# A change to a kernel

A Trainium2 kernel in raw Bass. Each change is traced through the code before it is run; then its result is given, and at the end why.

## The inputs

The reference program's inputs, by name, type and shape:

~~~text
L0_attn_x: float32 [1, 2048, 128]
L0_attn_w_down_q: float32 [64, 128]
L0_attn_w_down_kv: float32 [64, 128]
L0_attn_w_up_q: float32 [1024, 64]
L0_attn_w_up_k: float32 [1024, 64]
L0_attn_w_up_v: float32 [1024, 64]
L0_attn_w_out: float32 [128, 1024]
L0_attn_ln_scale: float32 [128]
L0_attn_ln_bias: float32 [128]
L0_ffn_Wg: float32 [16, 128]
L0_ffn_W1: float32 [16, 128, 128]
L0_ffn_b1: float32 [16, 128]
L0_ffn_W2: float32 [16, 128, 128]
L0_ffn_b2: float32 [16, 128]
L0_ffn_W3: float32 [16, 128, 128]
L0_ffn_b3: float32 [16, 128]
L1_attn_W_dkv: float32 [128, 32]
L1_attn_W_uk: float32 [32, 512]
L1_attn_W_uv: float32 [32, 512]
L1_attn_W_dq: float32 [128, 64]
L1_attn_W_uq: float32 [64, 512]
L1_attn_W_qr: float32 [64, 256]
L1_attn_W_kr: float32 [128, 32]
L1_attn_W_out: float32 [512, 128]
L1_attn_idx_wq: float32 [128, 256]
L1_attn_idx_wk: float32 [128, 64]
L1_attn_idx_w: float32 [4]
L1_attn_raw_delta: float32 [16]
L1_ffn_t_emb: float32 [4, 128]
L1_ffn_sw1: float32 [128, 256]
L1_ffn_sb1: float32 [256]
L1_ffn_sw3: float32 [128, 256]
L1_ffn_sb3: float32 [256]
L1_ffn_sw2: float32 [256, 128]
L1_ffn_sb2: float32 [128]
L1_ffn_w1: float32 [8, 128, 128]
L1_ffn_b1: float32 [8, 128]
L1_ffn_w2: float32 [8, 128, 128]
L1_ffn_b2: float32 [8, 128]
~~~

## The kernel

This version passes the check below. Parts that the changes do not touch are left out, as marked.

~~~python
import math
from contextlib import ExitStack
import numpy as np
import concourse.bass as bass
from concourse import mybir
F32 = mybir.dt.float32
F16 = mybir.dt.float16
BF16 = mybir.dt.bfloat16
U16 = mybir.dt.uint16
U32 = mybir.dt.uint32
ALU = mybir.AluOpType
ACT = mybir.ActivationFunctionType
# ... lines 13 to 37 left out
FAR = KTS - LW
# ... lines 39 to 239 left out
def aux_units():
# ... lines 241 to 250 left out
    return sorted(plan, key=lambda w: w[0])
# ... lines 252 to 257 left out
def heads(nc, dram, x, keep):
    with ExitStack() as ctx:
# ... lines 260 to 293 left out
        with nc.Block() as block:
            @block.gpsimd
            def _(pool):
# ... lines 297 to 321 left out
                for _, kind, n in sorted(work):
# ... lines 323 to 331 left out
            def _(act):
# ... lines 333 to 367 left out
                for _, kind, n in sorted(work):
# ... lines 369 to 377 left out
            def _(dve):
                def empty(kind, arg):
# ... lines 380 to 397 left out
                    elif kind == "v":
                        h, half = arg
                        if h >= 2:
                            dve.wait_ge(probs_used, (h - 1) * STEPS)
                        tiles = slice(8 * half, 8 * half + 8)
                        rows = bank.rearrange("p (t d) -> p t d", d=DH0)
                        dve.tensor_copy(v[h % 2][:, tiles, 0:DH0], rows).then_inc(v_own, 1)
                        dve.wait_ge(v_own, 2 * h + half + 1)
# ... lines 406 to 437 left out
                for _, _, kind, arg in sorted(work, key=lambda w: w[:2]):
# ... lines 439 to 445 left out
            def _(pe):
                def fill(kind, arg):
# ... lines 448 to 460 left out
                    elif kind == "v":
                        h, half = arg
                        if h == 2 and half == 0:
                            pe.wait_ge(weight_ready, len(WEIGHTS))
                        for t in range(8):
                            tok = (8 * half + t) * P
# ... lines 467 to 587 left out
DOWN_LAG = 3
def layer0_experts(nc, dram, x, ident, early, early_in):
    with ExitStack() as ctx:
# ... lines 591 to 640 left out
        with nc.Block() as block:
# ... lines 642 to 811 left out
            @block.tensor
            def _(pe):
                def stay_warm(out, count):
                    for _ in range(count):
                        pe.matmul(out[:], ident[:], ident[:].unsqueeze(1).broadcast_to([P, CH // P, P]), start=True,
                                  stop=True)
                stay_warm(up[0], WARM_LN)
                for c in range(NCH):
                    pe.wait_ge(normed, c + 1)
                    if c >= 2:
                        pe.wait_ge(xnT_ready, c - 1)
                    for j in range(4):
                        ins = pe.transpose(bank[c % 2][:, j * P:(j + 1) * P], xn[:, 4 * c + j, :], ident[:])
                    ins.then_inc(xnT_full, 1)
                pe.wait_ge(xnT_ready, NCH)
                pe.wait_ge(small_in, SMALL * 16)
                for t in range(NT):
                    ins = pe.matmul(bank[0][:, t * E0:(t + 1) * E0], xnT[:, t * P:(t + 1) * P], wg[:], start=True,
                                    stop=True)
                ins.then_inc(logits, 1)
                def turn_gates(c):
                    if c == 0:
                        pe.wait_ge(gated, 1)
                        stay_warm(bank[0], WARM_GATE)
                        pe.wait_ge(chosen_ready, 1)
                    elif c >= 2:
                        pe.wait_ge(weT_ready, c - 1)
                    for j in range(4):
                        ins = pe.transpose(bank[c % 2][0:E0, j * P:(j + 1) * P], s[:, 4 * c + j, :], ident[:])
                    ins.then_inc(weT_full, 1)
                def output_biases(c):
                    pe.wait_ge(weT_ready, NCH)
                    if c >= 2:
                        pe.wait_ge(bias_added, c - 1)
                    for j in range(4):
                        ins = pe.matmul(bank[c % 2][:, j * P:(j + 1) * P], weT[:, (4 * c + j) * P:(4 * c + j + 1) * P],
                                        b2[:], start=True, stop=True)
                    ins.then_inc(bias_full, 1)
                def put_down(n, c, m):
                    pe.wait_ge(lo_ready, n + 1)
                    if not known(n, 2):
                        pe.wait_ge(down_added, n - 1)
                    for j in range(4):
                        tokens, out = slice(j * P, (j + 1) * P), down[c % 2][:, j, :]
                        pe.matmul(out, hid_hi[c][:, tokens], w_hi[m][:, 2, :], start=True, stop=False)
                        pe.matmul(out, hid_hi[c][:, tokens], w_lo[m][:, 2, :], start=False, stop=False)
                        ins = pe.matmul(out, hid_lo[c][:, tokens], w_hi[m][:, 2, :], start=False, stop=True)
                    ins.then_inc(down_full, 1)
                def expert(e, m, ahead):
                    pe.wait_ge(w_lo_ready, e + 1)
                    for c in range(NCH):
                        n = e * NCH + c
                        cols = slice(c * CH, (c + 1) * CH)
                        if known(n, BIAS_AT + TURNED_AT) and n >= BIAS_AT:
                            for i in range(NCH // TURNED_AT):
                                turn_gates((n - BIAS_AT) * NCH // TURNED_AT + i)
                        elif known(n, BIAS_AT + TURNED_AT + NCH) and n >= BIAS_AT:
                            output_biases(n - BIAS_AT - TURNED_AT)
                        if not known(n, 2):
                            pe.wait_ge(hid_ready, n - 1)
                        for j, out in ((0, up[c % 2]), (1, gate[c % 2])):
                            pe.matmul(out[:], w_hi[m][:, j, :], xn_hi[:, cols], start=True, stop=False)
                            pe.matmul(out[:], w_hi[m][:, j, :], xn_lo[:, cols], start=False, stop=False)
                            ins = pe.matmul(out[:], w_lo[m][:, j, :], xn_hi[:, cols], start=False, stop=True)
                        ins.then_inc(up_full, 1)
                        if not known(n, DOWN_LAG):
                            before = (c - DOWN_LAG) % NCH
                            put_down(n - DOWN_LAG, before, m if c >= DOWN_LAG else (m - 1) % RING0)
                pe.wait_ge(xn_lo_ready, NCH)
                every_expert(pe, expert)
                for c in range(NCH - DOWN_LAG, NCH):
                    put_down((E0 - 1) * NCH + c, c, RING0 - 1)
KW = CKV + ROPE1
BESIDE = slice(KW, KW + CKV)
QW = 2 * ROPE1 + CKV
NQ = H1 * ROPE1
GROUP = 16
NG = P // GROUP
HALF = NG // 2
WIN = KTS
# ... lines 892 to 897 stand in the diff
FIRST_ROWS = T // 2
FIRST_JOB = 14
PACED_JOBS = 34
TOP_OPS = 3 * (FAR // 8)
ANGLES = ("cos_q", "sin_q", "cos_near", "sin_near")
def window(t, g):
    return max(t * P + GROUP * (g + 1) - WIN, 0)
def index_width(t):
    return KTS if t == 0 else t * P + P - LW
def early_weights(early):
    used = 0
    def part(rows, *dims):
        nonlocal used
        ap = early[0:rows, used:used + math.prod(dims)]
        used += math.prod(dims)
        return ap if len(dims) == 1 else ap.rearrange("p (h c) -> p h c", h=dims[0])
    return (part(P, KW), part(P, P), part(P, NIDX * P), part(DH1, H1, CQ), part(DH1, H1, CKV), part(DH1, H1, CKV),
            part(DH1, H1, D), part(CQ, H1, ROPE1 + CKV), part(CQ, D))
EARLY_WEIGHTS = ("wkvr", "widxk", "widxq", "wuq", "wuk", "wuv", "a1_wo", "wqr", "wdqT")
EARLY_LOADS = len(EARLY_WEIGHTS)
def rotate(eng, own, dst, mu, cos, sin, turned, swapped):
    own.mark(eng.tensor_tensor(turned, mu, cos, ALU.mult))
    lo, hi = slice(0, HALF1), slice(HALF1, ROPE1)
    last = lambda ap, cols: ap[(slice(None),) * (ap.ndim - 1) + (cols,)]
    own.mark(eng.tensor_tensor(last(swapped, lo), last(mu, hi), last(sin, lo), ALU.mult))
    own.mark(eng.tensor_tensor(last(swapped, hi), last(mu, lo), last(sin, hi), ALU.mult))
    own.wait()
    return eng.tensor_tensor(dst, turned, swapped, ALU.add)
def projections1(nc, dram, x, ident, keep):
    with ExitStack() as ctx:
        sb, ps, sem = allocators(nc, ctx)
        xnT = sb("a1_xnT", [P, T], F32)
        wkvr, widxk, widxq, wuq, wuk, wuv, wo, wqq, wdqT = early_weights(keep["space"])
        space = keep["space"]
        wq_all = space[:, 2 * T:2 * T + CH]
        mu_k, key_e = (space[:, 2 * T + i * CH:2 * T + (i + 1) * CH].rearrange("p (t r) -> p t r", t=NT)
                       for i in (1, 2))
        e = sb("softplus_e", [P, NT, H1, ROPE1], F32)
        u = sb("softplus_u", [P, NT, H1, ROPE1], F32)
        key_u = sb("softplus_key_u", [P, NT, ROPE1], F32)
        cos_k = sb("cos_k", [P, NT, ROPE1], F32)
        sin_k = sb("sin_k", [P, NT, ROPE1], F32)
        xn = u[:].rearrange("p t h r -> p t (h r)")[:, :, 0:D]
        near_key = keep["far"][RING - 1][:, 0:NT, :]
        last_e = e[:, NT - SOFT:].rearrange("p t h r -> p (t h r)")
        first_index = [last_e[:, P * t * (t + 1) // 2:P * t * (t + 1) // 2 + index_width(t)] for t in range(EARLY)]
        widest = index_width(EARLY - 1)
        first_relu = [keep["space"][:, 2 * T - (h + 1) * widest:2 * T - h * widest] for h in range(2)]
        first_relu.append(sb("first_relu", [P, widest], F32))
        first_top = sb("first_top", [P, 8], F32)
        first_place = sb("first_place", [P, FAR], U32)
        work = norm_work(sb, "2")
        bank = [ps(f"a1_bank{i}", [P, CH], F32) for i in range(4)]
        first_bank = [ps(f"first_bank{i}", [P, CH], F32) for i in range(2)]
        first_full, first_relued, first_scaled, first_summed = (sem("first_" + n) for n in (
            "full", "relued", "scaled", "summed"))
        far, placeT, place_ready, far_in, angle, angles_in, queries_ready, rows_ready, table_out = (
            keep[n] for n in ("far", "placeT", "place_ready", "far_in", "angle", "angles_in", "queries_ready",
                              "rows_ready", "table_out"))
        (w_in, var, std, own_sem, normed, full, free, abs_ready, e_ready, u_ready, ln_ready,
         near_ready, hi_ready, low_free, mu_ready) = (sem("a1_" + n) for n in (
             "w_in", "var", "std", "own", "normed", "full", "free", "abs_ready", "e_ready",
             "u_ready", "ln_ready", "near_ready", "hi_ready", "low_free", "mu_ready"))
        rows, QN, near, nout, qi, ki_hi, ki_lo = (
            keep[n] for n in ("rows", "queries", "near_keys", "nout", "qi", "ki_hi", "ki_lo"))
        in_order = lambda ap: ap.rearrange("p (t i b) -> p t b i", t=NCH, b=P // FAR)
        as_read = lambda ap: ap.rearrange("p (t b i) -> p t b i", t=NCH, b=P // FAR)
        loads = [(keep["idx_w"], "idx_w"), (keep["cap0"], "cap0"), (keep["cap"], "cap"), (cos_k, "cos_k"), (sin_k, "sin_k"),
                 (keep["mask"], "mask"), (keep["unit"], "unit"), (keep["cos_far"], "cos_far"),
                 (keep["sin_far"], "sin_far")]
        later = [i for i in range(NIDX * NCH) if i % NCH]
        queries = lambda lo, hi: [("q", t) for t in range(lo, hi)]
        jobs = [("wqq", 0), ("nout", 0), ("nout", 1), ("xnT", 0), ("ki", 0), ("qi", 0), ("xnT", 1), ("qi", NCH),
                ("kv", 0), ("qi", 2 * NCH), ("qi", 3 * NCH), ("xnT", 2), ("wall", 0), ("xnT", 3), ("kv", 1), ("ki", 1)]
        jobs += queries(0, 5) + [("ki", 2)] + queries(5, 9) + [("ki", 3)] + queries(9, NT)
        jobs += [("qi", i) for i in later] + [("near", c) for c in range(NCH)]
        by_vector = lambda kind, i: kind in ("ki", "qi")
        free_no = {j: n + 1 for n, j in enumerate(j for j in jobs if not by_vector(*j))}
        low_no = {j: n + 1 for n, j in enumerate(j for j in jobs if by_vector(*j))}
        scores = lambda t: [("score", t, h) for h in range(NIDX)]
        after = {
            ("kv", 0): [("begin", 0)],
            ("qi", 3 * NCH): [("finish", 0)],
            ("xnT", 2): scores(0) + [("rank", 0)],
            ("xnT", 3): scores(1),
            ("kv", 1): [("begin", 1)],
# ... lines 984 to 998 left out
        with nc.Block() as block:
# ... lines 1000 to 1013 left out
            def _(pool):
                pool.wait_ge(table_out[0], 16)
                for t, i in gather_list()[:FIRST_GATHERS]:
                    if i == 0:
                        pool.wait_ge(place_ready, t + 1)
                    n = FIRST_JOB + (i + (gathers(0) if t else 0)) * PACED_JOBS // FIRST_GATHERS
                    pool.wait_ge(full, n)
                    pool.indirect_dma_start(far[t][:, i, :], None, keep["table"][0:FIRST_ROWS, :],
                                            bass.IndirectOffsetOnAxis(ap=place_of(placeT, t, i), axis=0)
                                            ).then_inc(far_in[t][i // 16], 16)
# ... lines 1024 to 1162 left out
            def _(pe):
                def fill(n):
                    kind, i = jobs[n]
                    b = bank[n % 4]
                    before = jobs[n - 4] if n >= 4 else None
                    if before in free_no:
                        pe.wait_ge(free, free_no[before])
                    if before in low_no:
                        pe.wait_ge(low_free, low_no[before])
# ... lines 1172 to 1222 left out
PLACES = 6
PER = 4
UNITS = {t: 4 if t < 10 else 1 for t in range(3, NT)}
MADE = sorted(UNITS)
# ... lines 1227 to 1256 left out
def selected_schedule(slot, ranking):
    j = slot - A_SLOT
    group = lambda kind, j: [(kind, j // NG, j % NG)] if 0 <= j < NT * NG else []
    before = [w[1:] for w in ranking.get(slot - 1, []) if w[0] == "idx"]
    t, c, y = j // NG, (j + 1) // NG - 1, (j + 1) // NG - 2
    sums = {2: [("p", c, 0)], 3: [("p", c, 2)], 4: [("ctx", c, 0)], 6: [("p", c, 1)], 7: [("p", c, 3), ("ctx", c, 1)]}
    work = [("relu", *w) for w in before]
# ... lines 1264 to 1273 left out
    work += [("sum", *w) for w in before]
# ... lines 1275 to 1299 left out
def gather_list():
    return [(t, i) for t in range(NT) for i in range(gathers(t) - made(t))]
def place_of(placeT, t, i):
    column = FAR - gathers(t) + i
    return placeT[t % PLACES][:, column:column + 1]
def landed(t, half):
    each = lambda s: 16 if not half else 16 - made(s) if s else 0
    return 16 * sum(each(s) for s in range(t % RING, t + 1, RING))
def keys_no(t, half):
    return 2 * t + half if t else 1
def index_chunks(t):
    return [(lo, min(lo + CH, index_width(t))) for lo in range(0, index_width(t), CH)]
def selected_attention(nc, dram, x, ident, keep):
    with ExitStack() as ctx:
# ... lines 1314 to 1322 left out
        placeT, far, place_ready, far_in = (keep[n] for n in ("placeT", "far", "place_ready", "far_in"))
# ... lines 1324 to 1333 left out
        split = spare[:, 0:SPLIT * 2 * KW].rearrange("p (t k) -> p t k", t=SPLIT)
        placeB = spare[:, SPLIT * 2 * KW:SPLIT * 2 * KW + P * max(made(t) for t in MADE)]
        biggest = sb("biggest", [P, NG], F32)
        den = sb("a1_den", [P, NG], F32)
        score = [ps(f"a1_score{i}", [P, CH], F32) for i in range(3)]
        turn = [ps(f"a1_turn{i}", [P, CH], F32) for i in range(2)]
        idx = [ps(f"a1_idx{i}", [P, CH], F32) for i in range(2)]
        ctxp = ps("a1_ctx", [P, CH], F32)[BESIDE, :]
        (idx_full, relu_ready, summed, own_sem, keys_ready, turn_full, turn_free, score_full, first_ready,
         shift_ready, exp_ready, den_ready, normed, ctx_full, ctx_copied) = (sem("a1_" + n) for n in (
             "idx_full", "relu_ready", "summed", "own2", "keys_ready", "turn_full", "turn_free",
             "score_full", "first_ready", "shift_ready", "exp_ready", "den_ready", "normed_p", "ctx_full", "ctx_copied"))
        value_in, y_added, q_copied = (sem(n) for n in ("value_in", "y_added", "q_copied"))
        place16_ready, key_id_in, high_ready, split_ready, place_out, placeB_in, hot_ready, hot_used = (sem("a1_" + n) for n in (
            "place16_ready", "key_id_in", "high_ready", "split_ready", "place_out", "placeB_in", "hot_ready", "hot_used"))
        sums_done = lambda n: n - (n + NIDX - 1) // NIDX
        ranking = index_schedule()
        schedule = [w for slot in range(A_SLOT + (NT + 1) * NG) for w in selected_schedule(slot, ranking)]
        TURNS = ("q", "far", "make", "p", "y")
        order = [w for w in schedule if w[0] in TURNS]
        turn_no = {w: n + 1 for n, w in enumerate(order)}
        free_no = {w: n + 1 for n, w in enumerate(w for w in order if w[0] != "y")}
        idx_no = {w: n + 1 for n, w in enumerate(w for w in schedule if w[0] == "idx")}
        rotations = [w for w in schedule if w[0] in ("keys", "spin")]
        hots = [(t, k, kt) for t in MADE for k in range(UNITS[t]) for kt in range(t + 1)]
        hot_no = {h: n + 1 for n, h in enumerate(hots)}
        inner_no = {h: n + 1 for n, h in enumerate(h for h in hots if h[2] < h[0])}
        def ring_of(t):
            return NIDX * (2 if t > MADE[0] else 1)
        def hot_tile(t, k, kt):
            e = (k * (t + 1) + kt) % ring_of(t)
            return qi[:, e % NIDX, (e // NIDX) * CH:(e // NIDX + 1) * CH]
        def wait_used(eng, t, k, kt):
            if kt < t:
                eng.wait_ge(hot_used, inner_no[t, k, kt])
            else:
                eng.wait_ge(turn_full, turn_no["make", t, k])
        def paced(t, i):
            done = FIRST_GATHERS - gathers(0) if t == 1 else 0
            first, last = {1: (0, 4), 2: (4, 12), 3: (12, 18)}.get(t, (NG * (t - 2), NG * (t - 1)))
            turns = [sum(w[0] in TURNS for slot in range(A_SLOT + j) for w in selected_schedule(slot, ranking))
                     for j in (first, last)]
            return turns[0] + (turns[1] - turns[0]) * (i - done) // ((gathers(t) - made(t)) - done) + 1
        with nc.Block() as block:
            @block.sync
            def _(sp):
                def angles(k):
                    sp.wait_ge(queries_ready, 2 * (k - 1))
                    for j, n in enumerate(ANGLES):
                        sp.dma_start(angle[k % 2][:, j], dram[n][:, SPIN * k:SPIN * k + SPIN, :]
                                     ).then_inc(angles_in[k % 2], 16)
                def spread_places(t):
                    n, b = MADE.index(t), P // 32
                    out = dram["places"][n:n + 1, 0:made(t) * P]
                    sp.wait_ge(place16_ready, n + 1)
                    for k in range(b):
                        sp.dma_start(out[0].rearrange("(i b r) -> b i r", i=made(t), b=b)[k],
                                     place16[n % PLACES][32 * (k + 1) - made(t):32 * (k + 1), :]).then_inc(place_out, 16)
                    sp.wait_ge(place_out, (n + 1) * b * 16)
                    if n == 0:
                        sp.wait_ge(turn_free, free_no["q", 2, 3])
                    else:
                        sp.wait_ge(hot_ready, hot_no[t, 0, 0] - 1)
                    sp.dma_start(placeB[:, 0:made(t) * P], out.broadcast_to([P, made(t) * P])).then_inc(placeB_in, 16)
                sp.dma_start(key_id[:], dram["key_id"]).then_inc(key_id_in, 16)
                for t in range(NT):
                    sp.wait_ge(turn_free, free_no["q", t, 1])
                    sp.dma_start(qT[t % 2][KW:2 * KW, 1], qT[t % 2][0:KW, 1]).then_inc(q_copied, 16)
                    if t >= 2:
                        sp.wait_ge(ctx_full, 2 * (t - 1))
                    for g in range(NG):
                        sp.dma_start(value[t % 2][:, g, :], keep["table"][window(t, g):window(t, g) + WIN, 0:CKV]
                                     ).then_inc(value_in, 16)
                    if t + 1 in UNITS:
                        spread_places(t + 1)
                    if t % SPIN and 2 + t // SPIN < NT // SPIN:
                        angles(2 + t // SPIN)
                sp.wait_ge(summed, sums_done(len(idx_no)))
                for ap, name in zip(shared_weights(space), SHARED_WEIGHTS):
                    sp.dma_start(ap, dram[name]).then_inc(ahead["shared_in"], 16)
# ... lines 1414 to 1426 stand in the diff
            @block.scalar
            def _(act):
                def empty_turn(kind, t, i):
                    n = turn_no[kind, t, i]
                    src = turn[n % 2]
                    act.wait_ge(turn_full, n)
                    if kind == "q":
                        if t >= 2:
                            act.wait_ge(score_full, (t - 1) * NG)
                        half = slice(4 * (i % 2), 4 * (i % 2) + 4)
                        ins = act.activation(qT[t % 2][0:KW, 1 - i // 2, :, :, half].rearrange("k i a h -> k h (i a)"),
                                             src[0:KW, :].rearrange("k (h q) -> k h q", h=4), ACT.Copy)
                    elif kind == "far":
                        if NPAIR * t + i >= 2:
                            act.wait_ge(score_full, 2 * (NPAIR * t + i - 1))
                        ins = act.activation(farT[:, i % 2, :, :], src[:].rearrange("k (i l) -> k i l", i=4), ACT.Copy)
                    elif kind == "make":
                        if i == 0:
                            if t >= RING:
                                act.wait_ge(ctx_full, 2 * (t - RING + 1))
                        first = FAR - made(t) + PER * i
                        ins = act.activation(far[t % RING][:, first:first + PER, :],
                                             src[:, 0:PER * KW].rearrange("p (i k) -> p i k", i=PER), ACT.Copy)
                    elif kind == "p":
                        if t >= 1:
                            act.wait_ge(ctx_full, 2 * (t - 1) + i % 2 + 1)
                        keys = slice(0, P if i // 2 else WIN)
                        ins = act.activation(probsT[keys, i // 2, HALF * (i % 2):HALF * (i % 2) + HALF, :],
                                             src[keys, :].rearrange("p (g l) -> p g l", g=HALF), ACT.Copy)
                    ins.then_inc(turn_free, 1)
                def normed_ahead(part):
                    if part == 0:
                        act.wait_ge(ahead["var"], 1)
                        act.activation(ahead["norm"][3][:], ahead["norm"][2][:], ACT.Sqrt).then_inc(ahead["std"], 1)
                    elif part >= 3:
                        c = part - 3
                        act.wait_ge(ahead["full"], c + 1)
                        if c == 0:
                            act.wait_ge(place_ready, NT)
                        act.activation(by_class(index[1], c), idx[c % 2][:].rearrange("p (j r) -> p r j", r=E1), ACT.Copy
                                       ).then_inc(ahead["copied"], 1)
                for kind, t, i in schedule:
                    if (kind, t, i) == SPLIT_AFTER:
                        act.wait_ge(turn_full, turn_no["q", 1, 3])
                        act.activation(split[:, :, 0:KW], rows[:, 0:SPLIT, :], ACT.Copy).then_inc(high_ready, 1)
                    if kind in TURNS and kind != "y":
                        empty_turn(kind, t, i)
                    elif kind == "ahead":
                        normed_ahead(t)
                    elif kind == "relu":
                        n = idx_no["idx", t, i]
                        lo, hi = index_chunks(t)[i // NIDX]
                        act.wait_ge(idx_full, n)
                        h, values = i % NIDX, index[t % 2][:, lo:hi]
                        if h and n > NIDX:
                            act.wait_ge(summed, sums_done(n - NIDX))
                        elif h == 0 and t >= 2 and i == 0:
                            act.wait_ge(place_ready, t - 1)
                        act.activation(relu[h - 1][:, 0:hi - lo] if h else values, idx[n % 2][:, 0:hi - lo], ACT.Relu
                                       ).then_inc(relu_ready, 1)
                        if h == 0:
                            act.wait_ge(relu_ready, n)
                            act.activation(values, values, ACT.Copy, scale=keep["idx_w"][:, 0:1]
                                           ).then_inc(first_ready, 1)
                    elif kind == "exp":
                        n = t * NG + i
                        act.wait_ge(shift_ready, n + 1)
                        if t >= 1 and i % HALF == 0:
                            act.wait_ge(turn_full, turn_no["p", t - 1, 2 + i // HALF])
                        act.activation(probs[:, i, :], score[n % 3][:, 0:SC], ACT.Exp, bias=biggest[:, i:i + 1],
                                       accum_out=den[:, i:i + 1]).then_inc(exp_ready, 1)
                    elif kind == "norm":
                        row = probs[:, i, :]
                        act.wait_ge(den_ready, t * NG + i + 1)
                        act.activation(row, row, ACT.Copy, scale=den[:, i:i + 1]).then_inc(normed, 1)
                    elif kind == "ctx":
                        act.wait_ge(ctx_full, 2 * t + i + 1)
                        if t >= 1:
                            act.wait_ge(turn_full, turn_no["y", t - 1, 0])
                        half = slice(i * P // 2, (i + 1) * P // 2)
                        act.activation(ctxT[:, :, half], ctxp.rearrange("c (q h) -> c h q", h=H1), ACT.Copy
                                       ).then_inc(ctx_copied, 1)
            @block.vector
            def _(dve):
                own = Order(dve, own_sem)
                def rank(t, i):
# ... lines 1513 to 1528 left out
                    else:
                        own.wait()
                        if t >= PLACES:
                            before = t - PLACES
                            for half in range(2):
                                dve.wait_ge(far_in[before % RING][half], landed(before, half))
# ... lines 1535 to 1583 left out
                for kind, t, i in schedule:
# ... lines 1585 to 1609 left out
                    elif kind == "keys":
                        m = t % RING
                        dve.wait_ge(far_in[m][i], landed(t, i))
# ... lines 1613 to 1647 left out
            def _(pe):
# ... lines 1649 to 1661 left out
                def fill_turn(kind, t, i):
                    n = turn_no[kind, t, i]
                    b = turn[n % 2]
                    before = order[n - 3] if n > 2 else None
                    if before and before[0] == "y":
                        pe.wait_ge(y_added, before[1] + 1)
                    elif before:
                        pe.wait_ge(turn_free, free_no[before])
# ... lines 1670 to 1680 left out
                    for j in range(4):
# ... lines 1682 to 1685 left out
                        elif kind == "far":
                            first = (8 * i + 2 * j) % gathers(t)
                            rows_2 = far[t % RING][:, first:first + 2, :]
# ... lines 1689 to 1698 left out
                def scores(t, g):
# ... lines 1700 to 1710 left out
                    for j in range(4):
                        i = 4 * g + j
                        half = slice(KW * (i % 2), KW * (i % 2) + KW)
                        queries, keys = qT[t % 2][half, 1, i], farT[half, g // 2 % 2, i % 8 // 2, :]
# ... lines 1715 to 1717 left out
                def sums(t, c):
# ... lines 1719 to 1727 left out
                    for i in range(16 * c, 16 * c + 16):
                        cols = slice((i % 4) * 32, (i % 4 + 1) * 32)
                        ins = pe.matmul(ctxp[:, (i % 16) * 32:(i % 16 + 1) * 32], far[t % RING][:, i % gathers(t), 0:CKV],
# ... lines 1731 to 1763 left out
def layer1_attention(nc, dram, x, ident, space, early_in, ahead):
    with ExitStack() as ctx:
# ... lines 1766 to 1768 left out
        keep = {
# ... lines 1770 to 1787 left out
            "far": [sb(f"far{i}", [P, 32, KW], F32) for i in range(RING)],
            "placeT": [sb(f"placeT{i}", [P, FAR], U32) for i in range(PLACES)],
            "far_in": [[sem(f"far_in{i}{half}") for half in range(2)] for i in range(RING)],
# ... lines 1791 to 1809 left out
def layer1_experts(nc, dram, x, ident, space, ahead):
    with ExitStack() as ctx:
# ... lines 1812 to 1835 left out
        with nc.Block() as block:
# ... lines 1837 to 1907 left out
            def _(pe):
# ... lines 1909 to 1913 left out
                def rise(n):
                    if n >= 2:
                        pe.wait_ge(act_ready, n - 1)
                    if n < SHARED:
# ... lines 1918 to 1920 left out
                        cols, half = slice(c * CH, (c + 1) * CH), slice(k * P, (k + 1) * P)
                        pe.matmul(up[n % 2][:], sw1[:, half], xnT[:, cols], start=True, stop=True)
                        ins = pe.matmul(gate[n % 2][:], sw3[:, half], xnT[:, cols], start=True, stop=True)
# ... lines 1924 to 2067 left out
~~~

## The check

Each version is built for the chip and then run in the instruction-level simulator with its race detector on. The run must end, and the outputs must be finite and agree with the reference within bounds. A version can fail by a data race, a semaphore race, a deadlock, NaN or inf, wrong values, a read of memory that it has not written, or a refusal by the build. The simulator fills memory that was never written with NaN and refuses most reads of bytes that still belong to an earlier tile.

## Change 1, to the kernel above

~~~diff
--- before.py
+++ after.py
@@ -892,6 +892,7 @@
 SC = WIN + P
 SPIN = 2
 SOFT = 4
+IN_FLIGHT = 3
 RING = 4
 EARLY = 3
 FIRST_GATHERS = 16 + 24
@@ -1414,13 +1415,20 @@
                 sp.wait_ge(ahead["shared_in"], len(SHARED_WEIGHTS) * 16)
             @block.gpsimd
             def _(pool):
-                for t, i in gather_list()[FIRST_GATHERS:]:
+                listed = gather_list()
+                for n in range(FIRST_GATHERS, len(listed)):
+                    t, i = listed[n]
                     m = t % RING
                     if i == 0:
                         pool.wait_ge(place_ready, t + 1)
                         if t >= RING:
                             pool.wait_ge(ctx_full, 2 * (t - RING + 1))
                     pool.wait_ge(turn_full, paced(t, i))
+                    if (n - FIRST_GATHERS) % IN_FLIGHT == 0:
+                        for before, half in sorted({(s, c // 16) for s, c in listed[n - IN_FLIGHT:n]}):
+                            column = max(c for s, c in listed[n - IN_FLIGHT:n] if (s, c // 16) == (before, half))
+                            earlier = landed(before - RING, half) if before >= RING else 0
+                            pool.wait_ge(far_in[before % RING][half], earlier + 16 * (column - 16 * half + 1))
                     pool.indirect_dma_start(far[m][:, i, :], None, keep["table"],
                                             bass.IndirectOffsetOnAxis(ap=place_of(placeT, t, i), axis=0)
                                             ).then_inc(far_in[m][i // 16], 16)
~~~

### Trace

1. The diff, hunk by hunk.
   - Hunk 1 adds the constant `IN_FLIGHT = 3`. No buffer changes.
   - Hunk 2, in the gpsimd block of `selected_attention`, walks `listed` by index `n` from `FIRST_GATHERS`. When `(n - FIRST_GATHERS) % 3 == 0` it adds waits on `far_in[...][half]`. The gather, its destination `far[m][:, i, :]`, its index column and its increment stay as they were.

2. Is the issued sequence still the same? `listed[n]` for `n` from 40 upward gives the pairs that `gather_list()[FIRST_GATHERS:]` gave. `FIRST_GATHERS = 16 + 24`, `projections1` issues `gather_list()[:FIRST_GATHERS]`, and `listed[n - 3:n]` at `n = 40` is `listed[37:40]`, with no negative slice. `before`, `half`, `c` and `s` are local names, and `t`, `i` and `m` are not reassigned before the gather uses them. The sequence is unchanged.

3. Counts per tile. `landed` gives each tile 16 in half 0, and in half 1 gives 0 for tile 0 and `16 - made(s)` otherwise. The definitions of `gathers` and `made` are left out. From `FIRST_GATHERS`, `UNITS`, `PER` and the `make` destination (`first = FAR - made(t) + PER * i` in a 32-row `far`), tile 0 has 16 gathers, tiles 1 and 2 have 32, tiles 3 to 9 have 16 (made 16), and tiles 10 to 15 have 28 (made 4). These agree with the values that the vector engine waits for.

4. First trip, `n = 40`. The previous three entries are (1,21), (1,22), (1,23), so the only pair is (1,1) with column 23. The wait is `far_in[1][1] >= 0 + 16 * (23 - 16 + 1) = 128`. Could the semaphore be short? The projections block issued columns 16 to 23 of tile 1 with `.then_inc(far_in[t][i // 16], 16)`, eight gathers worth 128 on the same `keep["far_in"]` object. The value is reachable, and is exactly everything issued.

5. A tile boundary: tile 2 starts at entry 48, so the next checked index is `n = 49`, with entries (1,30), (1,31), (2,0). Waits: `far_in[1][1] >= 256` (16 gathers) and `far_in[2][0] >= 16` (one gather). Both equal the total issued.

6. A ring reuse: tile 4's half 0 uses `far_in[0][0]`. `earlier = landed(0, 0) = 256`; column 2, say, gives 256 + 48 = 304, against 16 gathers of tile 0 plus three of tile 4. Tile 11, half 1: `landed(7, 1)` sums tiles 3 and 7, both 0, so column 16 needs 16, and exactly one gather has raised `far_in[3][1]`. Tile 15, half 1: `landed(11, 1)` = 16 × 12 = 192. The last columns 25 to 27 reach at most 192 + 192 = 384, which `landed(15, 1)` also gives.

7. Can different increments meet a wait? The Trainium skill warns that two DMAs in flight on one semaphore can fill an intermediate count with partial completions from the later one. Here the pair's maximum column is the newest one issued in that half, because columns ascend and Pool issues the next gather only after the wait. Each threshold is therefore the whole sum of the issued increments, and no later gather exists to supply part of it. The hazard needs a threshold below the sum; there is none.

8. Can Pool stall for ever? `pool.wait_ge(place_ready, ...)`, `ctx_full` and `turn_full` come before the new wait, as before. The new wait depends only on gathers already issued. Their index columns were ready at issue, and a DMA in flight waits for no semaphore: the Trainium skill states that DMA engines do not wait on semaphores. No edge runs from a later Pool instruction back to those transfers, so no cycle forms. Later gathers are merely delayed; the vector engine's `landed` waits hold it until they arrive.

9. Do the neighbours lose an order? No wait is removed. `far[m]` reuse stays behind `ctx_full`, and `placeT` reuse stays behind the vector engine's wait on `landed(before, half)`. Pool may wait on the semaphore that its own DMA raises, so the operand is legal. No space is allocated.

10. Weighing. The riskiest addition is the threshold at a tile boundary or ring reuse; `earlier + 16 * (column - 16 * half + 1)` closes it by equalling the issued total in every trip worked. The change only adds order, so the forecast is a pass, with slower gathers possible.

Verdict before the run: it passes the check (chance of passing: 94 in 100).

### Result

The version passed the check.

## Why change 1 passed

A near version failed with a semaphore race:

~~~text
SemaphoreRace: Pool (I-34847) waits for semaphore $179 far_in11 >= 144, which can be met by Pool (I-34838) (incremented it to 144) and also by Pool (I-34843) (incremented it to 160): on hardware the wait may pass after either.
~~~

From that version to this one:

~~~diff
--- before.py
+++ after.py
@@ -893,5 +893,5 @@
 SPIN = 2
 SOFT = 4
-IN_FLIGHT = 2
+IN_FLIGHT = 3
 RING = 4
 EARLY = 3
@@ -1425,8 +1425,9 @@
                             pool.wait_ge(ctx_full, 2 * (t - RING + 1))
                     pool.wait_ge(turn_full, paced(t, i))
-                    before, column = listed[n - IN_FLIGHT]
-                    half = column // 16
-                    pool.wait_ge(far_in[before % RING][half],
-                                 landed(before - RING, half) * (before >= RING) + 16 * (column - 16 * half + 1))
+                    if (n - FIRST_GATHERS) % IN_FLIGHT == 0:
+                        for before, half in sorted({(s, c // 16) for s, c in listed[n - IN_FLIGHT:n]}):
+                            column = max(c for s, c in listed[n - IN_FLIGHT:n] if (s, c // 16) == (before, half))
+                            earlier = landed(before - RING, half) if before >= RING else 0
+                            pool.wait_ge(far_in[before % RING][half], earlier + 16 * (column - 16 * half + 1))
                     pool.indirect_dma_start(far[m][:, i, :], None, keep["table"],
                                             bass.IndirectOffsetOnAxis(ap=place_of(placeT, t, i), axis=0)
~~~

The easiest place to break is the new wait on a `far_in` semaphore that several gathers raise in turn. The Trainium skill says a DMA posts its 16 as separate completions from engines that finish independently, so a later transfer can fill an intermediate count. The message applies the checker's form of that rule: no wait may be met by an increment that it did not count, unless that increment is ordered after the wait or after the increments that the wait counted.

The near version waited for `listed[n - IN_FLIGHT]` with `IN_FLIGHT = 2`, so one newer gather was already out. For (1,24) the threshold is 16 × (24 − 16 + 1) = 144, while (1,25) raises the same semaphore to 160. The message names these values on `far_in11`; which gather each id stands for is likely, by the arithmetic.

The passing version takes `listed[n - IN_FLIGHT:n]`, whose last entry is the newest gather issued, and uses `max` over the columns of each tile and half. At n = 43 the entries are (1,24), (1,25), (1,26) and the threshold is 176, everything issued on that semaphore. `earlier` adds the ring's older tiles. Pool issues the next gather after the wait, so no newer increment can meet it. `if (n - FIRST_GATHERS) % IN_FLIGHT == 0` makes Pool wait once per three gathers.

On a chip. No chip run of this version is shown, and a pass in the simulator leaves that open.

The trace in hindsight. The forecast was right. Step 7 decided it: each threshold equals the whole sum issued on its semaphore. Step 8 rightly closed the stall, since the waits concern only gathers already issued.

Step 6 is false in "The last columns 25 to 27 reach at most 192 + 192 = 384" as a wait: with 360 entries the last checked index is n = 358, whose entries are columns 23 to 25 of tile 15, so the last threshold is 192 + 160 = 352. The semaphore itself ends at 384. Its examples with column 2 of tile 4 and column 16 of tile 11 are not waits of the code either: the checked indices n = 100 and n = 238 end at column 3, for 256 + 64 = 320, and at column 17, for 32, and both are again everything issued.

Step 3's tile counts rest on left-out definitions of `gathers` and `made`; the message's 144 and 160 fit columns 24 and 25 of tile 1. The pass settles the doubts about race and deadlock in the simulator only.

To carry over. When a wait is added on a semaphore raised by successive DMAs, compare its threshold with the sum of all increments issued on that semaphore at that point. If a newer transfer is already out and its increment is not ordered after those that the wait counts, the count does not identify the older one.
